# A change to a kernel

A Trainium2 kernel in Tile for eight cores. Each change is traced through the code before it is run; then its result is given, and at the end why.

## The inputs

From the reference program:

~~~python
kernel_name = 'mk_xattn_seq_d2_seqx_r2_0ebb34'
~~~

The reference program's inputs, by name, type and shape, before any split over the cores:

~~~text
x: bfloat16 [4, 2048, 512]
ctx_1024: bfloat16 [4, 77, 512]
L0_xattn_Wq: bfloat16 [512, 512]
L0_xattn_Wk: bfloat16 [512, 512]
L0_xattn_Wv: bfloat16 [512, 512]
L0_xattn_gamma_x: bfloat16 [512]
L0_xattn_beta_x: bfloat16 [512]
L0_xattn_gamma_f: bfloat16 [512]
L0_xattn_beta_f: bfloat16 [512]
L1_xattn_W_qkv: bfloat16 [1536, 512]
L1_xattn_b_qkv: bfloat16 [1536]
L1_xattn_W_o: bfloat16 [512, 512]
L1_xattn_b_o: bfloat16 [512]
L1_xattn_ln_gamma: bfloat16 [512]
L1_xattn_ln_beta: bfloat16 [512]
~~~

## The kernel

This version passes the check below.

~~~python
import numpy as np
import ml_dtypes
import concourse.bass as bass
import concourse.tile as tile
from concourse import mybir
from concourse.libnrt import (
    PhysicalAddress,
    get_dma_mask_from_physical,
    logical_to_physical_core_id,
)
BF = mybir.dt.bfloat16
F32 = mybir.dt.float32
AF = mybir.ActivationFunctionType
ALU = mybir.AluOpType
POOL = mybir.EngineType.Pool
SP = mybir.EngineType.SP
D = 512
NK = 77
SCALE = 1.0 / float(np.sqrt(32.0))
EPS = 1e-5
LO, HI = 2.0 ** -60, 2.0 ** 60
ORDER = """
    wu.13 xb.0 xb.1 xa.0 xa.1 cb xl.0 xl.1 xr.0 xr.1 ca pm.0 xn.0 cl xn.1 cr pme.0 cn tr.0.0 ct.0 tre.0.0 cte.0 ct.1
    xb.3 p.0.0.1 cte.1 xa.3 xb.2 p.0.0.0 xl.3 pe.0.0.1 xa.2 xr.3 xl.2 xn.3 k.0 xr.2 pe.0.0.0 xn.2 ke.0 pm.1 pme.1
    xb.5 s.0.1 tr.0.1 xb.4 e.0.1.0 e.0.1.3 xa.5 v.0 xa.4 tre.0.1 e.0.1.2 e.0.1.1 xl.4 s.0.0 ve.0:a xb.7 p.0.1.0 xb.6
    e.0.0.1 bv e.0.0.3 w.0.1.1 w.0.1.0 pe.0.1.0 xa.6 wr.0.1.1 p.0.1.1 xa.7 wn.0.1.1 xl.6 xl.7 wr.0.1.0 xr.6 wn.0.1.0
    xr.7 e.0.0.0 k.1 xn.6 pe.0.1.1 x1.1:p xn.7 w.0.0.0 e.0.0.2 ke.1 tr.0.3 xl.5 xr.4 xr.5 s.0.2 tre.0.3 v.1 e.0.2.0
    e.0.2.1 e.0.2.3 xn.5 w.0.2.0 | e.0.2.2 wr.0.0.0 p.0.3.1 xn.4 ve.1:a wr.0.2.0 wn.0.0.0 wn.0.2.0 s.0.3 pe.0.3.1:d
    w.0.2.1 e.0.3.2 p.0.3.0 e.0.3.3 wr.0.2.1 wn.0.2.1 e.0.3.0 x1.2 e.0.3.1 w.0.3.1 pe.0.3.0 w.0.0.1 wr.0.3.1 tr.0.2
    wn.0.3.1 wr.0.0.1 s.0.6 tre.0.2 w.0.3.0 e.0.6.3 bb e.0.6.2 e.0.6.0 wn.0.0.1 e.0.6.1 wr.0.3.0 p.0.2.0 x1.0
    wn.0.3.0 bo x1.3:p w.0.6.0 pe.0.2.0:d s.0.7 p.0.2.1 wr.0.6.0 e.0.7.2 x1b.0 wn.0.6.0 e.0.7.0 e.0.7.1 tr.1.0
    e.0.7.3 x1b.2 pe.0.2.1:d w.0.6.1 tre.1.0:a w.0.7.0 wr.0.6.1 s.0.4 x1b.1 wr.0.7.0 wn.0.6.1 tr.1.1 e.0.4.3
    wn.0.7.0 x1.6 e.0.4.2 p.1.0.0 x1b.3 e.0.4.1 e.0.4.0 tre.1.1:a w.0.4.1 x1b.6 s.0.5 wr.0.4.1 wn.0.4.1 w.0.7.1
    pe.1.0.0 p.1.1.0 wr.0.7.1 e.0.5.2 wn.0.7.1 e.0.5.0 x1.7:p p.1.1.1 e.0.5.3 pe.1.1.0 e.0.5.1 w.0.5.1 x1b.7
    pe.1.1.1:d tr.1.3 w.0.5.0 wr.0.5.1 tre.1.3 s.1.3 p.1.0.1 wr.0.5.0 e.1.3.1 wn.0.5.1 e.1.3.3 wn.0.5.0 e.1.3.2 x1.5
    p.1.3.0 pe.1.0.1 x1b.5 e.1.3.0 w.1.3.1 pe.1.3.0 s.1.2 wr.1.3.1 wn.1.3.1 w.1.3.0 e.1.2.1 p.1.3.1 e.1.2.0 wr.1.3.0
    wn.1.3.0 e.1.2.3 e.1.2.2 w.1.2.0 pe.1.3.1 t2.3 wr.1.2.0 w.1.2.1 wn.1.2.0 t2e.3 s.1.0 wr.1.2.1 w.0.4.0 wn.1.2.1
    e.1.0.3 o.3 e.1.0.1 wr.0.4.0 wn.0.4.0 e.1.0.0 e.1.0.2 x1.4:p t2.2 oa.3 w.1.0.0 t2e.2 w.1.0.1 wr.1.0.0 s.1.1 ob.3
    x1b.4 o.2 e.1.1.2 wn.1.0.0 e.1.1.1 og.3 wr.1.0.1 wn.1.0.1 e.1.1.0 tr.1.2 e.1.1.3 oa.2 ol.3 w.1.1.0 tre.1.2:a
    w.1.1.1 ob.2 s.1.6 wr.1.1.1 t2.0 og.2 or.3 e.1.6.1 wn.1.1.1 p.1.2.1 t2e.0:d ol.2 e.1.6.2 on.3 e.1.6.0 wr.1.1.0
    ga.3 o.0 or.2 pe.1.2.1 wn.1.1.0 gb.3 e.1.6.3 on.2 t2.1 oa.0 w.1.6.1 ga.2:p t2e.1 w.1.6.0 s.1.7 wr.1.6.1 ob.0 o.1
    e.1.7.1 wr.1.6.0 gb.2:p og.0 wn.1.6.1 e.1.7.3 wn.1.6.0 ol.0 e.1.7.0 p.1.2.0 oa.1 or.0 e.1.7.2 on.0 w.1.7.0 ob.1
    pe.1.2.0 ga.0:p t2.6 w.1.7.1 wr.1.7.0 t2e.6:d s.1.5 og.1 wn.1.7.0 o.6 ol.1 wr.1.7.1 e.1.5.0 gb.0 or.1 wn.1.7.1
    e.1.5.2 on.1 e.1.5.3 t2.7 oa.6 e.1.5.1 ga.1:p w.1.5.1 t2e.7 s.1.4 ob.6 w.1.5.0 wr.1.5.1 e.1.4.3 gb.1:p og.6 o.7
    wn.1.5.1 ol.6 wr.1.5.0 e.1.4.2 wn.1.5.0 or.6 e.1.4.1 w.1.4.1 on.6 e.1.4.0 t2.5 oa.7 ga.6:p t2e.5 w.1.4.0
    wr.1.4.1 ob.7 o.5 wr.1.4.0 gb.6:p og.7 wn.1.4.1 ol.7 fl.0 or.7 on.7 wn.1.4.0 ga.7:p fl.1 t2.4 oa.5 t2e.4 gb.7
    o.4 ob.5 og.5 ol.5 oa.4 or.5 on.5 ob.4 ga.5 og.4 gb.5 ol.4 or.4 on.4 ga.4 gb.4
"""
def input_shard_spec():
    return {}
def kernel(tc, ins, outs):
    nc = tc.nc
    out = outs[0][:, :, :].flatten_outer_dims()
    x = ins["x"][:, :, :].flatten_outer_dims()
    ctx = ins["ctx_1024"][:, :, :].flatten_outer_dims()
    out_v = out[:, :].rearrange("(r p c) d -> c p r d", r=8, p=128)
    ident_np = np.eye(128, dtype=np.float32).astype(ml_dtypes.bfloat16)
    ident_d = nc.inline_tensor(ident_np, name="ident_c")
    from contextlib import ExitStack
    with ExitStack() as es, ExitStack() as es_main:
        const = es.enter_context(tc.tile_pool(name="const", bufs=1))
        wk = es_main.enter_context(tc.tile_pool(name="work", bufs=2))
        sm = es_main.enter_context(tc.tile_pool(name="small", bufs=4))
        ps_m = es_main.enter_context(tc.tile_pool(name="ps_m", bufs=2, space=bass.MemoryType.PSUM))
        ps_s = es_main.enter_context(tc.tile_pool(name="ps_s", bufs=4, space=bass.MemoryType.PSUM))
        ps_o = es_main.enter_context(tc.tile_pool(name="ps_o", bufs=2, space=bass.MemoryType.PSUM))
        pid = nc.sync.partition_id()
        def ctile(shape, name, dt=BF):
            return const.tile(shape, dt, name=name)
        ident = ctile([128, 128], "ident")
        ctx_sb = ctile([NK, D], "ctx_sb")
        prm = ctile([16, 128], "prm")
        prb = ctile([12, 128], "prb")
        x_sb = ctile([128, 8, D], "x_sb")
        w0 = {n: ctile([128, 4, D], n) for n in ("Wk", "Wq", "Wv")}
        wqkvT = ctile([128, 4, 3 * D], "wqkvT")
        woT = ctile([128, 4, D], "woT")
        bo_b = ctile([128, D], "bo_b")
        bo2 = ctile([128, D], "bo2", F32)
        warm = ctile([128, D], "warm")
        g_b = ctile([128, D], "g_b")
        b_b = ctile([128, D], "b_b")
        xr = x[bass.ds(pid * 1024, 1024), :].rearrange("(p c) d -> p c d", p=128)
        def wload(eng, n):
            eng.dma_start(out=w0[n][:], in_=ins["L0_xattn_" + n][:, :].rearrange("(j p) d -> p j d", p=128))
        def xload(c0, c1):
            nc.sync.dma_start(out=x_sb[:, c0:c1, :], in_=xr[:, c0:c1, :])
        nc.scalar.dma_start(out=ident[:], in_=ident_d[:, :])
        vecs = [("L0_xattn_gamma_f", 8), ("L0_xattn_beta_f", 12), ("L0_xattn_gamma_x", 0), ("L0_xattn_beta_x", 4)]
        for n, k in vecs:
            nc.scalar.dma_start(out=prm[k:k + 4, :], in_=ins[n][:].rearrange("(j p) -> j p", p=128))
        nc.scalar.preload_act_table_set("natural_log_exp_and_others")
        xload(0, 1)
        xload(1, 2)
        nc.sync.dma_start(out=ctx_sb[:], in_=ctx[bass.ds((pid // 2) * NK, NK), :])
        wload(nc.sync, "Wq")
        wload(nc.sync, "Wk")
        xload(2, 4)
        wload(nc.sync, "Wv")
        nc.sync.dma_start(out=prb[:], in_=ins["L1_xattn_b_qkv"][:].rearrange("(j p) -> j p", p=128))
        xload(4, 8)
        nc.sync.dma_start_transpose(out=wqkvT[:], in_=ins["L1_xattn_W_qkv"][:, :])
        nc.sync.dma_start_transpose(out=woT[:], in_=ins["L1_xattn_W_o"][:, :])
        nc.sync.dma_start(out=bo_b[:], in_=ins["L1_xattn_b_o"][:].partition_broadcast(128))
        for t, n in ((g_b, "L1_xattn_ln_gamma"), (b_b, "L1_xattn_ln_beta")):
            nc.sync.dma_start(out=t[:], in_=ins[n][:].partition_broadcast(128))
        eps_t = ctile([128, 1], "eps_t", F32)
        nc.vector.memset(eps_t[:], EPS)
        nc.vector.memset(warm[:], 0.0)
        recv = [ctile([128, 7, D + 2 * (c == 7)], f"recv{c}") for c in range(8)]
        nc.gpsimd.memset(recv[7][:, :, D:], 1.0)
        cK = [ctile([128, 4, 96], f"cK{l}") for l in range(2)]
        kT = [ctile([128, 4, 96], f"kT{l}") for l in range(2)]
        vp = [ctile([128, 4, 2, 2, 33], f"vp{l}") for l in range(2)]
        vr = [ctile([128, 4, 4, 33], f"vr{l}") for l in range(2)]
        for l in range(2):
            nc.gpsimd.memset(cK[l][:, :, NK:96], 0.0)
            nc.gpsimd.memset(kT[l][:, :, NK:96], 0.0)
            nc.gpsimd.memset(vp[l][:], 0.0)
            nc.gpsimd.memset(vr[l][:], 0.0)
            for gi in range(2):
                nc.gpsimd.memset(vp[l][64 * gi:64 * gi + 64, :, :, gi, 32], 1.0)
            for g in range(4):
                nc.gpsimd.memset(vr[l][32 * g:32 * g + 13, :, g, 32], 1.0)
        def affine(eng, dst, src, g, b):
            if eng == "act":
                kw = {}
                if g is not None:
                    kw["scale"] = g
                if b is not None:
                    kw["bias"] = b
                nc.scalar.activation(out=dst, in_=src, func=AF.Identity if kw else AF.Copy, **kw)
            elif g is not None:
                nc.vector.tensor_scalar(out=dst, in0=src, scalar1=g, scalar2=b, op0=ALU.mult, op1=ALU.add)
            elif b is not None:
                nc.vector.tensor_scalar(out=dst, in0=src, scalar1=b, scalar2=None, op0=ALU.add)
            else:
                nc.vector.tensor_copy(out=dst, in_=src)
        prmT = ctile([128, 28], "prmT", F32)
        def col(k, j):
            return None if k is None else prmT[:, 4 * k + j:4 * k + j + 1]
        GX, BX, GF, BFc, BQ, BK, BV = range(7)
        def wsl(l, kind, j, c0, c1):
            if l == 0:
                return w0["W" + kind][:, j, c0:c1]
            o = {"q": 0, "k": D, "v": 2 * D}[kind]
            return wqkvT[:, j, o + c0:o + c1]
        N = 256
        fn = ctile([NK, D], "fn")
        rden = ctile([128, 2, 8, 4, 4], "rden", F32)
        bvb = ctile([128, 4, 128], "bvb")
        V = {}
        def new(key, shape, dt=BF, pool=wk, bufs=2, tag=None):
            nm = tag or key.split()[0]
            V[key] = pool.tile(shape, dt, name=nm, tag=nm, bufs=bufs)
            return V[key]
        def eng(default):
            return {"a": "act", "d": "dve", "p": "pool", "": default}[V["eng"]]
        def vec(default):
            return {"dve": nc.vector, "pool": nc.gpsimd}[eng(default)]
        def mm(key, shape, dt=F32):
            V[key] = ps_m.tile(shape, dt, name="m_" + key.split()[0], tag="mm")
            return V[key]
        def ln_steps(pre, key, src, p):
            def bn():
                nc.vector.bn_stats(out=new(f"{pre}_st {key}", [p, 6], F32, sm, 4)[:], in_=src())
            def ag():
                nc.vector.bn_aggr(out=new(f"{pre}_mv {key}", [p, 2], F32, sm, 4)[:], in_=V[f"{pre}_st {key}"][:])
            def ln():
                nc.scalar.activation(out=new(f"{pre}_ln {key}", [p, 1], F32, sm, 4)[:],
                                     in_=V[f"{pre}_mv {key}"][:, 1:2], func=AF.Ln, bias=eps_t[:p, :], scale=1.0)
            def rs():
                nc.scalar.activation(out=new(f"{pre}_rs {key}", [p, 1], F32, sm, 4)[:],
                                     in_=V[f"{pre}_ln {key}"][:], func=AF.Exp, scale=-0.5)
            return bn, ag, ln, rs
        def ln_apply(pre, key, out, src):
            nc.vector.tensor_scalar(out=out[:], in0=src, scalar1=V[f"{pre}_mv {key}"][:, 0:1],
                                    scalar2=V[f"{pre}_rs {key}"][:, 0:1], op0=ALU.subtract, op1=ALU.mult)
        def warmup(n):
            for _ in range(n):
                w = ps_m.tile([128, 512], F32, name="warm_ps", tag="mm")
                nc.tensor.matmul(w[:], warm[:, 0:128], warm[:], start=True, stop=True)
        def pm(k):
            src, n = ((prm, 16), (prb, 12))[k]
            nc.tensor.transpose(mm(f"pp {k}", [128, 16], BF)[:, 0:n], src[:], ident[0:n, 0:n])
        def pme(k):
            n = (16, 12)[k]
            nc.vector.tensor_copy(out=prmT[:, 16 * k:16 * k + n], in_=V[f"pp {k}"][:, 0:n])
        cb, ca, cl, cr = ln_steps("c", "0", lambda: ctx_sb[:], NK)
        def cn():
            ln_apply("c", "0", fn, ctx_sb[:])
        def ct(l):
            pt = mm(f"pt {l}", [128, 4, NK + 1], BF)
            for j in range(4):
                nc.tensor.transpose(pt[:, j, 0:NK], (fn, ctx_sb)[l][:, j * 128:(j + 1) * 128], ident[0:NK, 0:NK])
        def cte(l):
            pt = V[f"pt {l}"]
            if l == 0:
                for j in range(4):
                    affine(eng("act"), cK[l][:, j, 0:NK], pt[:, j, 0:NK], col(GF, j), col(BFc, j))
            else:
                affine("dve", cK[l][:, :, 0:NK], pt[:, :, 0:NK], None, None)
        def k(l):
            pk = mm(f"pk {l}", [128, 4, NK])
            for g in range(4):
                for j in range(4):
                    nc.tensor.matmul(pk[:, g, :], wsl(l, "k", j, g * 128, g * 128 + 128), cK[l][:, j, 0:NK],
                                     start=(j == 0), stop=(j == 3))
        def ke(l):
            pk = V[f"pk {l}"]
            if l == 0:
                affine("dve", kT[l][:, :, 0:NK], pk[:], None, None)
            else:
                for g in range(4):
                    affine("dve", kT[l][:, g, 0:NK], pk[:, g, :], None, col(BK, g))
        def v(l):
            pv = mm(f"pv {l}", [96, 512])
            for j in range(4):
                nc.tensor.matmul(pv[:], cK[l][:, j, :], wsl(l, "v", j, 0, D), start=(j == 0), stop=(j == 3))
        def ve(l):
            pv = V[f"pv {l}"]
            for gi in range(2):
                affine(eng("dve"), vp[l][64 * gi:64 * gi + 64, :, :, gi, 0:32].rearrange("q r p e -> q p r e"),
                       pv[0:64, :].rearrange("q (p gi r e) -> q p gi r e", p=2, gi=2, r=4)[:, :, gi, :, :], None, None)
            for g in range(4):
                affine(eng("dve"), vr[l][32 * g:32 * g + 32, :, g, 0:32],
                       pv[64:96, 128 * g:128 * g + 128].rearrange("q (r e) -> q r e", r=4), None, None)
        def bv():
            for j in range(4):
                nc.vector.tensor_copy(out=bvb[:, j, :], in_=col(BV, j).broadcast_to([128, 128]))
        def bb():
            pb = mm("pb 0", [128, 512])
            for j in range(4):
                nc.tensor.matmul(pb[:], bvb[:, j, :], woT[:, j, :], start=(j == 0), stop=(j == 3))
        def bo():
            nc.vector.tensor_tensor(out=bo2[:], in0=V["pb 0"][:], in1=bo_b[:], op=ALU.add)
        xs = [ln_steps("x", str(t), lambda t=t: x_sb_t(t), 128) for t in range(8)]
        def x_sb_t(t):
            return x_sb[:, t, :]
        def xb(t):
            xs[t][0]()
        def xa(t):
            xs[t][1]()
        def xl(t):
            xs[t][2]()
        def xr_(t):
            xs[t][3]()
        def xn(t):
            ln_apply("x", str(t), new(f"xn{t % 2} {t}", [128, D], bufs=3), x_sb[:, t, :])
        def tr(l, c):
            pt = mm(f"ptr{l} {c}", [128, 4, N], BF)
            for j in range(4):
                for t in (2 * c, 2 * c + 1):
                    src = V[f"xn{t % 2} {t}"] if l == 0 else V[f"x1_{t % 2} {t}"]
                    nc.tensor.transpose(pt[:, j, t % 2 * 128:t % 2 * 128 + 128], src[:, j * 128:(j + 1) * 128], ident[:])
        def tre(l, c):
            pt, dst = V[f"ptr{l} {c}"], new(f"T{l} {c}", [128, 4, N], bufs=3)
            if l == 0:
                for j in range(4):
                    affine("dve", dst[:, j, :], pt[:, j, :], col(GX, j), col(BX, j))
            else:
                for j in (0, 2):
                    affine(eng("dve"), dst[:, j:j + 2, :], pt[:, j:j + 2, :], None, None)
        def p(l, c, h):
            pq = mm(f"pq{l}{h} {c}", [128, 2, N])
            for g in range(2):
                for j in range(4):
                    o = (2 * h + g) * 128
                    nc.tensor.matmul(pq[:, g, :], wsl(l, "q", j, o, o + 128), V[f"T{l} {c}"][:, j, :],
                                     start=(j == 0), stop=(j == 3))
        def pe(l, c, h):
            pq = V[f"pq{l}{h} {c}"]
            qT = new(f"qT{l}{h} {c}", [128, 2, N], bufs=3)
            if l == 0:
                affine(eng("act"), qT[:], pq[:], None, None)
            else:
                for g in range(2):
                    affine(eng("act"), qT[:, g, :], pq[:, g, :], None, col(BQ, 2 * h + g))
        def s(l, t):
            q = [V[f"qT{l}{h} {t // 2}"] for h in range(2)]
            cs = slice(t % 2 * 128, t % 2 * 128 + 128)
            ss = V["s", l, t] = [ps_s.tile([128, 3, 128], F32, name="s") for _ in range(4)]
            for pr in range(2):
                for gi in range(2):
                    for r in range(4):
                        rows = slice(32 * r, 32 * r + 32)
                        nc.tensor.matmul(ss[r][64 * gi:64 * gi + 64, pr, :], kT[l][rows, 2 * pr + gi, 0:64],
                                         q[pr][rows, gi, cs], start=True, stop=True,
                                         tile_position=(32 * r, 64 * gi), skip_group_check=True)
            for g in range(4):
                for r in range(4):
                    rows = slice(32 * r, 32 * r + 32)
                    nc.tensor.matmul(ss[r][32 * g:32 * g + 32, 2, :], kT[l][rows, g, 64:96], q[g // 2][rows, g % 2, cs],
                                     start=True, stop=True, tile_position=(32 * r, 32 * g), skip_group_check=True)
        def e(l, t, r):
            nc.scalar.activation(out=new(f"P{r} {l} {t}", [128, 3, 128], bufs=4)[:], in_=V["s", l, t][r][:],
                                 func=AF.Exp, scale=SCALE)
        def w(l, t, h):
            o = V["o", l, t, h] = ps_o.tile([128, 2, 4, 33], F32, name="o")
            for i in range(2):
                r = 2 * h + i
                P = V[f"P{r} {l} {t}"]
                of = o[:, i, :, :].rearrange("q g e -> q (g e)")
                nc.tensor.matmul(of, P[:, 2, :], vr[l][:, r, :, :].rearrange("q g e -> q (g e)"),
                                 start=True, stop=False, skip_group_check=True)
                for pr in range(2):
                    nc.tensor.matmul(of[:, 66 * pr:66 * pr + 66], P[:, pr, :],
                                     vp[l][:, r, pr, :, :].rearrange("q g e -> q (g e)"),
                                     start=False, stop=True, skip_group_check=True)
        def wr(l, t, h):
            nc.vector.reciprocal(out=rden[:, l, t, 2 * h:2 * h + 2, :], in_=V["o", l, t, h][:, :, :, 32])
        def wn(l, t, h):
            y = V[f"y{l} {t}"] if f"y{l} {t}" in V else new(f"y{l} {t}", [128, D], bufs=4)
            nc.vector.tensor_tensor(out=y[:].rearrange("q (g r e) -> q r g e", g=4, r=4)[:, 2 * h:2 * h + 2, :, :],
                                    in0=V["o", l, t, h][:, :, :, 0:32],
                                    in1=rden[:, l, t, 2 * h:2 * h + 2, :].unsqueeze(3).broadcast_to([128, 2, 4, 32]),
                                    op=ALU.mult)
        def x1(t):
            vec("dve").tensor_tensor(out=new(f"x1_{t % 2} {t}", [128, D], bufs=3)[:], in0=V[f"y0 {t}"][:],
                                    in1=x_sb[:, t, :], op=ALU.add)
        def x1b(t):
            nc.gpsimd.tensor_tensor(out=new(f"x1b {t}", [128, D], bufs=4)[:], in0=V[f"x1_{t % 2} {t}"][:],
                                    in1=bo2[:], op=ALU.add)
        def t2(t):
            pt = mm(f"pt2 {t}", [128, 4, 128], BF)
            for j in range(4):
                nc.tensor.transpose(pt[:, j, :], V[f"y1 {t}"][:, j * 128:(j + 1) * 128], ident[:])
        def t2e(t):
            affine(eng("act"), new(f"T2 {t}", [128, 4, 128], bufs=3)[:], V[f"pt2 {t}"][:], None, None)
        def o(t):
            po = mm(f"po {t}", [128, 512])
            for j in range(4):
                nc.tensor.matmul(po[:], V[f"T2 {t}"][:, j, :], woT[:, j, :], start=(j == 0), stop=(j == 3))
        def oa(t):
            nc.vector.tensor_tensor(out=new(f"xf {t}", [128, D], bufs=4)[:], in0=V[f"po {t}"][:],
                                    in1=V[f"x1b {t}"][:], op=ALU.add)
        fs = [ln_steps("f", str(t), lambda t=t: V[f"xf {t}"][:], 128) for t in range(8)]
        def ob(t):
            fs[t][0]()
        def og(t):
            fs[t][1]()
        def ol(t):
            fs[t][2]()
        def or_(t):
            fs[t][3]()
        def on(t):
            ln_apply("f", str(t), new(f"xfn {t}", [128, D], bufs=4), V[f"xf {t}"][:])
        def ga(t):
            vec("dve").tensor_tensor(
                out=new(f"xfg {t}", [128, D], bufs=3)[:], in0=V[f"xfn {t}"][:], in1=g_b[:], op=ALU.mult)
        fin = [ctile([128, D + 2 * (t == 7)], f"fin{t}") for t in range(8)]
        def gb(t):
            vec("dve").tensor_tensor(
                out=fin[t][:, 0:D], in0=V[f"xfg {t}"][:], in1=b_b[:], op=ALU.add)
            deliver(V["cc"], t, fin[t])
        def fl(part):
            flat = rden[:].rearrange("q l c r g -> q (l c r g)")
            c0, c1 = ((0, 240), (240, 256))[part]
            ge = sm.tile([128, 240], F32, name="ge")
            le = sm.tile([128, 240], F32, name="le")
            ok = V[f"ok {part}"] = sm.tile([128, 1], F32, name=f"ok{part}")
            nc.vector.tensor_scalar(out=ge[:, 0:c1 - c0], in0=flat[:, c0:c1], scalar1=LO, scalar2=None, op0=ALU.is_ge)
            nc.vector.scalar_tensor_tensor(out=le[:, 0:c1 - c0], in0=flat[:, c0:c1], scalar=HI,
                                           in1=ge[:, 0:c1 - c0], op0=ALU.is_le, op1=ALU.mult)
            nc.vector.tensor_reduce(out=ok[:], in_=le[:, 0:c1 - c0], axis=mybir.AxisListType.X, op=ALU.min)
            if part:
                nc.vector.tensor_tensor(out=fin[7][:, D:], in0=ok[:].broadcast_to([128, 2]),
                                        in1=V["ok 0"][:].broadcast_to([128, 2]), op=ALU.mult)
        def fallback():
            with tc.tile_pool(name="fb", bufs=1) as fp, tc.tile_pool(name="fb2", bufs=2) as fq, \
                    tc.tile_pool(name="fb_ps", bufs=2, space=bass.MemoryType.PSUM) as pp, tc.For_i(0, 64, 1) as i:
                def tl(shape, name, dt=BF):
                    return fp.tile(shape, dt, name="fb_" + name)
                def ps(shape, dt=F32):
                    return pp.tile(shape, dt, name="fb_ps_" + dt.name)
                def normalize(dst, src, n):
                    st = tl([n, 6], f"st{n}", F32)
                    mv = tl([n, 1, 2], f"mv{n}", F32)
                    ln = tl([n, 1], f"ln{n}", F32)
                    nc.vector.bn_stats(out=st[:], in_=src[:])
                    nc.vector.bn_aggr(out=mv[:, 0, :], in_=st[:])
                    nc.scalar.activation(out=ln[:], in_=mv[:, :, 1], func=AF.Ln, bias=eps_t[:n, :], scale=1.0)
                    nc.scalar.activation(out=ln[:], in_=ln[:], func=AF.Exp, scale=-0.5)
                    nc.vector.tensor_scalar(out=dst[:], in0=src[:], scalar1=mv[:, 0, 0:1], scalar2=ln[:, 0:1],
                                            op0=ALU.subtract, op1=ALU.mult)
                def tr(src, n, name, g=None, b=None):
                    pt = ps([128, 4, 128], BF)
                    dst = tl([128, 4, n], name)
                    for j in range(4):
                        nc.tensor.transpose(pt[:, j, 0:n], src[:, j * 128:(j + 1) * 128], ident[0:n, 0:n])
                        affine("dve", dst[:, j, :], pt[:, j, 0:n], col(g, j), col(b, j))
                    return dst
                def dims(l, kind, srcT, n, b):
                    pq = ps([128, 4, 128])
                    dst = tl([128, 4, n], "d" + kind)
                    for g in range(4):
                        for j in range(4):
                            nc.tensor.matmul(pq[:, g, 0:n], wsl(l, kind, j, g * 128, g * 128 + 128), srcT[:, j, :],
                                             start=(j == 0), stop=(j == 3))
                        affine("dve", dst[:, g, :], pq[:, g, 0:n], None, col(b, g))
                    return dst
                def attend(l, xT, cT):
                    qT = dims(l, "q", xT, 128, BQ if l else None)
                    kk = dims(l, "k", cT, NK, BK if l else None)
                    pv = ps([128, 512])
                    for j in range(4):
                        nc.tensor.matmul(pv[0:NK, :], cT[:, j, :], wsl(l, "v", j, 0, D), start=(j == 0), stop=(j == 3))
                    v = tl([NK, D], "v")
                    nc.vector.tensor_copy(out=v[:], in_=pv[0:NK, :])
                    y = tl([128, D], "y")
                    for h in range(16):
                        g, r = divmod(h, 4)
                        rows = slice(32 * r, 32 * r + 32)
                        s = ps([128, 512])
                        nc.tensor.matmul(s[:, 0:NK], qT[rows, g, :], kk[rows, g, :], start=True, stop=True,
                                         tile_position=(32 * r, 0))
                        m = fq.tile([128, 3], F32, name="fb_m")
                        nc.vector.tensor_reduce(out=m[:, 0:1], in_=s[:, 0:NK], axis=mybir.AxisListType.X, op=ALU.max)
                        nc.vector.tensor_scalar(out=m[:, 0:1], in0=m[:, 0:1], scalar1=-SCALE, scalar2=None, op0=ALU.mult)
                        p = fq.tile([128, NK], BF, name="fb_p")
                        nc.scalar.activation(out=p[:], in_=s[:, 0:NK], func=AF.Exp, bias=m[:, 0:1], scale=SCALE)
                        nc.vector.tensor_reduce(out=m[:, 1:2], in_=p[:], axis=mybir.AxisListType.X, op=ALU.add)
                        nc.vector.reciprocal(out=m[:, 2:3], in_=m[:, 1:2])
                        pt = ps([128, 4, 128], BF)
                        nc.tensor.transpose(pt[0:NK, 0, :], p[:], ident[:])
                        pT = fq.tile([NK, 128], BF, name="fb_pT")
                        nc.vector.tensor_copy(out=pT[:], in_=pt[0:NK, 0, :])
                        o = ps([128, 512])
                        nc.tensor.matmul(o[:, 0:32], pT[:], v[:, 32 * h:32 * h + 32], start=True, stop=True)
                        nc.vector.tensor_scalar(out=y[:, 32 * h:32 * h + 32], in0=o[:, 0:32], scalar1=m[:, 2:3],
                                                scalar2=None, op0=ALU.mult)
                    return y
                xt, ct = tl([128, D], "x"), tl([NK, D], "c")
                nc.sync.dma_start(out=xt[:], in_=x[bass.ds(i * 128, 128), :])
                nc.sync.dma_start(out=ct[:], in_=ctx[bass.ds((i // 16) * NK, NK), :])
                xn, cn = tl([128, D], "xn"), tl([NK, D], "cn")
                normalize(xn, xt, 128)
                normalize(cn, ct, NK)
                y = attend(0, tr(xn, 128, "xT", GX, BX), tr(cn, NK, "cT", GF, BFc))
                x1 = tl([128, D], "x1")
                nc.vector.tensor_tensor(out=x1[:], in0=y[:], in1=xt[:], op=ALU.add)
                y = attend(1, tr(x1, 128, "xT"), tr(ct, NK, "cT"))
                yT = tr(y, 128, "xT")
                po = ps([128, 512])
                for j in range(4):
                    nc.tensor.matmul(po[:], yT[:, j, :], woT[:, j, :], start=(j == 0), stop=(j == 3))
                xf = tl([128, D], "xf")
                nc.vector.tensor_tensor(out=xf[:], in0=x1[:], in1=bo2[:], op=ALU.add)
                nc.vector.tensor_tensor(out=xf[:], in0=po[:], in1=xf[:], op=ALU.add)
                normalize(xn, xf, 128)
                nc.vector.tensor_tensor(out=xn[:], in0=xn[:], in1=g_b[:], op=ALU.mult)
                nc.vector.tensor_tensor(out=xn[:], in0=xn[:], in1=b_b[:], op=ALU.add)
                nc.sync.dma_start(out=out[bass.ds(i * 128, 128), :], in_=xn[:])
        def deliver(cc, c, f):
            nc.sync.dma_start(out=out_v[c, :, 0, :], in_=f[:, 0:D])
            for arm in tc.SwitchCoreId([POOL, SP], n=256):
                rank = arm.logical % 8
                base = arm.logical - rank
                node = arm.node_id_4 & 1
                phys = [logical_to_physical_core_id(base + r, node, trn_type="TRN2") for r in range(8)]
                dst = PhysicalAddress.from_phys(phys[0])
                masks = [get_dma_mask_from_physical(phys[r], phys[0]) for r in range(8)]
                if rank == 0:
                    cc.wait_entry_barrier(synchronizes=[recv[c][:]])
                    cc.wait_inc(cc.sems[c], sum(bin(k).count("1") for k in masks[1:]), acquire=[recv[c][:]])
                    nc.sync.dma_start(out=out_v[c, :, 1:8, :], in_=recv[c][:, :, 0:D])
                else:
                    cc.remote_dma(recv[c][:, rank - 1, :], f[:], remote_sem=cc.sems[c], pid=dst.pnc,
                                  routing_id=dst.rid, dma_engine_mask=masks[rank])
        STEP = dict(wu=warmup, pm=pm, pme=pme, cb=cb, ca=ca, cl=cl, cr=cr, cn=cn, ct=ct, cte=cte, k=k, ke=ke, v=v, ve=ve,
                    bv=bv, bb=bb, bo=bo, xb=xb, xa=xa, xl=xl, xr=xr_, xn=xn, tr=tr, tre=tre, p=p, pe=pe, s=s, e=e, w=w,
                    wr=wr, wn=wn, x1=x1, x1b=x1b, t2=t2, t2e=t2e, o=o, oa=oa, ob=ob, og=og, ol=ol, on=on, ga=ga,
                    gb=gb, fl=fl)
        STEP["or"] = or_
        def run(order):
            for tok in order.split():
                call, _, V["eng"] = tok.partition(":")
                name, *args = call.split(".")
                STEP[name](*map(int, args))
        MAN = {mybir.EngineType.PE, mybir.EngineType.Activation, mybir.EngineType.DVE}
        first, second = ORDER.split("|")
        with tc.manual_schedule(engines=MAN):
            run(first)
        with tc.collective(replica_groups=[list(range(8))], shared_outs=[r[:] for r in recv], sems=8) as cc, \
                tc.manual_schedule(engines=MAN):
            V["cc"] = cc
            run(second)
        fl8 = ctile([128, 8], "fl8")
        okall = ctile([128, 1], "okall")
        one = ctile([128, 1], "one")
        cnt = ctile([1, 1], "cnt", mybir.dt.int32)
        nc.vector.memset(one[:], 1.0)
        nc.vector.tensor_copy(out=fl8[:, 1:8], in_=recv[7][:, :, D])
        nc.vector.tensor_copy(out=fl8[:, 0:1], in_=fin[7][:, D:D + 1])
        nc.vector.tensor_reduce(out=okall[:], in_=fl8[:], axis=mybir.AxisListType.X, op=ALU.min)
        pc = ps_m.tile([1, 1], F32, name="pc", tag="mm")
        nc.tensor.matmul(pc[:], okall[:], one[:], start=True, stop=True)
        nc.vector.tensor_copy(out=cnt[:], in_=pc[:])
        n_ok = nc.values_load(cnt[0:1, 0:1], min_val=0, max_val=128)
        es_main.close()
        with tc.If(n_ok < 128):
            fallback()
~~~

## The check

Each version is built for the chip and then run in the instruction-level simulator with its race detector on. The run must end, and the outputs must be finite and agree with the reference within bounds. A version can fail by a data race, a semaphore race, a deadlock, NaN or inf, wrong values, a read of memory that it has not written, or a refusal by the build. The simulator fills memory that was never written with NaN and refuses most reads of bytes that still belong to an earlier tile. Tile gives a tile its slot at its first write; tiles of one tag take their slots in the order in which the code first writes them, while other ready work may be reordered; a deadlock over slots is found when the kernel is built.

## Change 1, to the kernel above

~~~diff
--- before.py
+++ after.py
@@ -20,31 +20,31 @@
 EPS = 1e-5
 LO, HI = 2.0 ** -60, 2.0 ** 60
 ORDER = """
-    wu.13 xb.0 xb.1 xa.0 xa.1 cb xl.0 xl.1 xr.0 xr.1 ca pm.0 xn.0 cl xn.1 cr pme.0 cn tr.0.0 ct.0 tre.0.0 cte.0 ct.1
-    xb.3 p.0.0.1 cte.1 xa.3 xb.2 p.0.0.0 xl.3 pe.0.0.1 xa.2 xr.3 xl.2 xn.3 k.0 xr.2 pe.0.0.0 xn.2 ke.0 pm.1 pme.1
-    xb.5 s.0.1 tr.0.1 xb.4 e.0.1.0 e.0.1.3 xa.5 v.0 xa.4 tre.0.1 e.0.1.2 e.0.1.1 xl.4 s.0.0 ve.0:a xb.7 p.0.1.0 xb.6
-    e.0.0.1 bv e.0.0.3 w.0.1.1 w.0.1.0 pe.0.1.0 xa.6 wr.0.1.1 p.0.1.1 xa.7 wn.0.1.1 xl.6 xl.7 wr.0.1.0 xr.6 wn.0.1.0
-    xr.7 e.0.0.0 k.1 xn.6 pe.0.1.1 x1.1:p xn.7 w.0.0.0 e.0.0.2 ke.1 tr.0.3 xl.5 xr.4 xr.5 s.0.2 tre.0.3 v.1 e.0.2.0
-    e.0.2.1 e.0.2.3 xn.5 w.0.2.0 | e.0.2.2 wr.0.0.0 p.0.3.1 xn.4 ve.1:a wr.0.2.0 wn.0.0.0 wn.0.2.0 s.0.3 pe.0.3.1:d
-    w.0.2.1 e.0.3.2 p.0.3.0 e.0.3.3 wr.0.2.1 wn.0.2.1 e.0.3.0 x1.2 e.0.3.1 w.0.3.1 pe.0.3.0 w.0.0.1 wr.0.3.1 tr.0.2
-    wn.0.3.1 wr.0.0.1 s.0.6 tre.0.2 w.0.3.0 e.0.6.3 bb e.0.6.2 e.0.6.0 wn.0.0.1 e.0.6.1 wr.0.3.0 p.0.2.0 x1.0
-    wn.0.3.0 bo x1.3:p w.0.6.0 pe.0.2.0:d s.0.7 p.0.2.1 wr.0.6.0 e.0.7.2 x1b.0 wn.0.6.0 e.0.7.0 e.0.7.1 tr.1.0
-    e.0.7.3 x1b.2 pe.0.2.1:d w.0.6.1 tre.1.0:a w.0.7.0 wr.0.6.1 s.0.4 x1b.1 wr.0.7.0 wn.0.6.1 tr.1.1 e.0.4.3
-    wn.0.7.0 x1.6 e.0.4.2 p.1.0.0 x1b.3 e.0.4.1 e.0.4.0 tre.1.1:a w.0.4.1 x1b.6 s.0.5 wr.0.4.1 wn.0.4.1 w.0.7.1
-    pe.1.0.0 p.1.1.0 wr.0.7.1 e.0.5.2 wn.0.7.1 e.0.5.0 x1.7:p p.1.1.1 e.0.5.3 pe.1.1.0 e.0.5.1 w.0.5.1 x1b.7
-    pe.1.1.1:d tr.1.3 w.0.5.0 wr.0.5.1 tre.1.3 s.1.3 p.1.0.1 wr.0.5.0 e.1.3.1 wn.0.5.1 e.1.3.3 wn.0.5.0 e.1.3.2 x1.5
-    p.1.3.0 pe.1.0.1 x1b.5 e.1.3.0 w.1.3.1 pe.1.3.0 s.1.2 wr.1.3.1 wn.1.3.1 w.1.3.0 e.1.2.1 p.1.3.1 e.1.2.0 wr.1.3.0
-    wn.1.3.0 e.1.2.3 e.1.2.2 w.1.2.0 pe.1.3.1 t2.3 wr.1.2.0 w.1.2.1 wn.1.2.0 t2e.3 s.1.0 wr.1.2.1 w.0.4.0 wn.1.2.1
-    e.1.0.3 o.3 e.1.0.1 wr.0.4.0 wn.0.4.0 e.1.0.0 e.1.0.2 x1.4:p t2.2 oa.3 w.1.0.0 t2e.2 w.1.0.1 wr.1.0.0 s.1.1 ob.3
-    x1b.4 o.2 e.1.1.2 wn.1.0.0 e.1.1.1 og.3 wr.1.0.1 wn.1.0.1 e.1.1.0 tr.1.2 e.1.1.3 oa.2 ol.3 w.1.1.0 tre.1.2:a
-    w.1.1.1 ob.2 s.1.6 wr.1.1.1 t2.0 og.2 or.3 e.1.6.1 wn.1.1.1 p.1.2.1 t2e.0:d ol.2 e.1.6.2 on.3 e.1.6.0 wr.1.1.0
-    ga.3 o.0 or.2 pe.1.2.1 wn.1.1.0 gb.3 e.1.6.3 on.2 t2.1 oa.0 w.1.6.1 ga.2:p t2e.1 w.1.6.0 s.1.7 wr.1.6.1 ob.0 o.1
-    e.1.7.1 wr.1.6.0 gb.2:p og.0 wn.1.6.1 e.1.7.3 wn.1.6.0 ol.0 e.1.7.0 p.1.2.0 oa.1 or.0 e.1.7.2 on.0 w.1.7.0 ob.1
-    pe.1.2.0 ga.0:p t2.6 w.1.7.1 wr.1.7.0 t2e.6:d s.1.5 og.1 wn.1.7.0 o.6 ol.1 wr.1.7.1 e.1.5.0 gb.0 or.1 wn.1.7.1
-    e.1.5.2 on.1 e.1.5.3 t2.7 oa.6 e.1.5.1 ga.1:p w.1.5.1 t2e.7 s.1.4 ob.6 w.1.5.0 wr.1.5.1 e.1.4.3 gb.1:p og.6 o.7
-    wn.1.5.1 ol.6 wr.1.5.0 e.1.4.2 wn.1.5.0 or.6 e.1.4.1 w.1.4.1 on.6 e.1.4.0 t2.5 oa.7 ga.6:p t2e.5 w.1.4.0
-    wr.1.4.1 ob.7 o.5 wr.1.4.0 gb.6:p og.7 wn.1.4.1 ol.7 fl.0 or.7 on.7 wn.1.4.0 ga.7:p fl.1 t2.4 oa.5 t2e.4 gb.7
-    o.4 ob.5 og.5 ol.5 oa.4 or.5 on.5 ob.4 ga.5 og.4 gb.5 ol.4 or.4 on.4 ga.4 gb.4
+    wu.13 xb.0 xb.1 xa.0 xa.1 cb xl.0 xl.1 xr.0 xr.1 ca pm.0 xn.0 cl pme.0 xn.1 cr cn tr.0.0 ct.0 tre.0.0 cte.0 ct.1
+    xb.2 p.0.0.0 cte.1 xa.2 xb.3 xl.2 k.0 pe.0.0.0 xa.3 xr.2 xl.3 ke.0 pm.1 xr.3 xn.2 p.0.0.1 xn.3 pme.1 xb.5 tr.0.1
+    xb.4 pe.0.0.1 xa.5 s.0.0 xa.4 tre.0.1 xl.5 xl.4 v.0 xr.5 e.0.0.3 e.0.0.2 xn.5 xr.4 e.0.0.0 p.0.1.0 xb.7 e.0.0.1
+    xg.5 ve.0:a xb.6 s.0.1 pe.0.1.0:d xh.5 e.0.1.1 xa.6 xn.4 w.0.0.1 e.0.1.0 xa.7 p.0.1.1 xg.4 xl.7 wr.0.0.1 e.0.1.2
+    wn.0.0.1 xr.7 xl.6 xn.7 e.0.1.3 w.0.1.0 k.1 xh.4 pe.0.1.1 wr.0.1.0 wn.0.1.0 xr.6 s.0.3 ke.1 xg.7 w.0.1.1 td.2
+    e.0.3.3 w.0.0.0 xn.6 e.0.3.0 v.1 wr.0.1.1 wr.0.0.0 e.0.3.1 wn.0.1.1 xg.6 e.0.3.2 wn.0.0.0 x1.1 w.0.3.0 ve.1:a
+    w.0.3.1 x1.0 xh.7 s.0.2 wr.0.3.0 wr.0.3.1 wn.0.3.0 tr.1.0 wn.0.3.1 e.0.2.1 xh.6 p.0.2.0 e.0.2.0 tre.1.0 e.0.2.2
+    e.0.2.3 x1.3:p w.0.2.0 td.3 pe.0.2.0:d p.0.2.1 wr.0.2.0 wn.0.2.0 w.0.2.1 pe.0.2.1 p.1.0.1 wr.0.2.1 wn.0.2.1
+    x1.2:p s.0.5 pe.1.0.1:d p.1.0.0 lw | e.0.5.0 e.0.5.1 x1b.0 e.0.5.2 w.0.5.0 e.0.5.3 tr.1.1 wr.0.5.0 x1b.3
+    pe.1.0.0 wn.0.5.0 w.0.5.1 tre.1.1 s.0.4 p.0.3.0 x1b.2 e.0.4.2 wr.0.5.1 wn.0.5.1 e.0.4.0 x1.5 e.0.4.1 p.1.1.1
+    x1b.1 e.0.4.3 pe.0.3.0 s.1.1 x1b.5 pe.1.1.1:d w.0.4.0 e.1.1.2 w.0.4.1 e.1.1.1 wr.0.4.0 p.1.1.0 wn.0.4.0 e.1.1.3
+    wr.0.4.1 e.1.1.0 wn.0.4.1 w.1.1.1 x1.4 pe.1.1.0 s.1.0 wr.1.1.1 x1b.4 w.1.1.0 wn.1.1.1 e.1.0.2 p.0.3.1 e.1.0.1
+    wr.1.1.0 wn.1.1.0 e.1.0.3 e.1.0.0 t2.1 pe.0.3.1 w.1.0.1 t2e.1:d s.1.2 w.1.0.0 wr.1.0.1 e.1.2.1 o.1 wn.1.0.1
+    e.1.2.0 wr.1.0.0 e.1.2.2 wn.1.0.0 e.1.2.3 w.1.2.0 oa.1 t2.0 s.0.6 t2e.0:d w.1.2.1 e.0.6.3 tr.1.2 ob.1 e.0.6.0
+    o.0 e.0.6.2 wr.1.2.1 og.1 e.0.6.1 wn.1.2.1 ol.1 wr.1.2.0 tre.1.2:a wn.1.2.0 w.0.6.0 s.1.3 oa.0 w.0.6.1 or.1
+    wr.0.6.0 e.1.3.0 ob.0 p.1.2.1 e.1.3.3 wr.0.6.1 e.1.3.2 wn.0.6.0 e.1.3.1 og.0 t2.2 on.1 ol.0 w.1.3.1 wn.0.6.1
+    pe.1.2.1 ga.1:p s.0.7 t2e.2:d or.0 w.1.3.0 e.0.7.1 on.0 p.1.2.0 e.0.7.2 x1.6:p wr.1.3.0 wr.1.3.1 e.0.7.0
+    wn.1.3.0 wn.1.3.1 e.0.7.3 w.0.7.0 ga.0 pe.1.2.0 gb.1:p t2.3 wr.0.7.0 w.0.7.1 gb.0 t2e.3 s.1.4 wn.0.7.0 wr.0.7.1
+    x1b.6 o.2 wn.0.7.1 e.1.4.0 e.1.4.1 x1.7 e.1.4.3 tr.1.3 x1b.7 e.1.4.2 oa.2 w.1.4.0 tre.1.3:a w.1.4.1 ob.2 s.1.5
+    wr.1.4.1 o.3 og.2 e.1.5.2 wn.1.4.1 wr.1.4.0 ol.2 e.1.5.1 wn.1.4.0 e.1.5.0 p.1.3.1 oa.3 or.2 e.1.5.3 on.2 p.1.3.0
+    ob.3 pe.1.3.1 ga.2 og.3 t2.4 gb.2 pe.1.3.0 w.1.5.0 t2e.4:d w.1.5.1 ol.3 s.1.7 or.3 wr.1.5.0 wr.1.5.1 o.4 on.3
+    e.1.7.3 wn.1.5.0 e.1.7.0 ga.3 e.1.7.1 wn.1.5.1 gb.3:p e.1.7.2 oa.4 t2.5 s.1.6 t2e.5 ob.4 w.1.7.0 w.1.7.1 e.1.6.2
+    og.4 wr.1.7.0 o.5 ol.4 wr.1.7.1 e.1.6.3 wn.1.7.0 wn.1.7.1 or.4 e.1.6.0 on.4 w.1.6.1 e.1.6.1 oa.5 t2.7 ga.4:p
+    w.1.6.0 t2e.7 wr.1.6.1 ob.5 wr.1.6.0 o.7 og.5 gb.4 ol.5 wn.1.6.0 or.5 wn.1.6.1 on.5 t2.6 oa.7 t2e.6 ga.5 ob.7
+    o.6 gb.5 og.7 fl.0 ol.7 or.7 on.7 oa.6 ga.7:p fl.1 ob.6 gb.7 og.6 ol.6 or.6 on.6 ga.6 gb.6
 """
 def input_shard_spec():
     return {}
@@ -76,7 +76,8 @@
         wqkvT = ctile([128, 4, 3 * D], "wqkvT")
         woT = ctile([128, 4, D], "woT")
         bo_b = ctile([128, D], "bo_b")
-        bo2 = ctile([128, D], "bo2", F32)
+        gx_b = ctile([128, D], "gx_b")
+        bx_b = ctile([128, D], "bx_b")
         warm = ctile([128, D], "warm")
         g_b = ctile([128, D], "g_b")
         b_b = ctile([128, D], "b_b")
@@ -99,11 +100,9 @@
         wload(nc.sync, "Wv")
         nc.sync.dma_start(out=prb[:], in_=ins["L1_xattn_b_qkv"][:].rearrange("(j p) -> j p", p=128))
         xload(4, 8)
+        for t, n in ((gx_b, "L0_xattn_gamma_x"), (bx_b, "L0_xattn_beta_x")):
+            nc.sync.dma_start(out=t[:], in_=ins[n][:].partition_broadcast(128))
         nc.sync.dma_start_transpose(out=wqkvT[:], in_=ins["L1_xattn_W_qkv"][:, :])
-        nc.sync.dma_start_transpose(out=woT[:], in_=ins["L1_xattn_W_o"][:, :])
-        nc.sync.dma_start(out=bo_b[:], in_=ins["L1_xattn_b_o"][:].partition_broadcast(128))
-        for t, n in ((g_b, "L1_xattn_ln_gamma"), (b_b, "L1_xattn_ln_beta")):
-            nc.sync.dma_start(out=t[:], in_=ins[n][:].partition_broadcast(128))
         eps_t = ctile([128, 1], "eps_t", F32)
         nc.vector.memset(eps_t[:], EPS)
         nc.vector.memset(warm[:], 0.0)
@@ -148,7 +147,6 @@
         N = 256
         fn = ctile([NK, D], "fn")
         rden = ctile([128, 2, 8, 4, 4], "rden", F32)
-        bvb = ctile([128, 4, 128], "bvb")
         V = {}
         def new(key, shape, dt=BF, pool=wk, bufs=2, tag=None):
             nm = tag or key.split()[0]
@@ -225,15 +223,6 @@
             for g in range(4):
                 affine(eng("dve"), vr[l][32 * g:32 * g + 32, :, g, 0:32],
                        pv[64:96, 128 * g:128 * g + 128].rearrange("q (r e) -> q r e", r=4), None, None)
-        def bv():
-            for j in range(4):
-                nc.vector.tensor_copy(out=bvb[:, j, :], in_=col(BV, j).broadcast_to([128, 128]))
-        def bb():
-            pb = mm("pb 0", [128, 512])
-            for j in range(4):
-                nc.tensor.matmul(pb[:], bvb[:, j, :], woT[:, j, :], start=(j == 0), stop=(j == 3))
-        def bo():
-            nc.vector.tensor_tensor(out=bo2[:], in0=V["pb 0"][:], in1=bo_b[:], op=ALU.add)
         xs = [ln_steps("x", str(t), lambda t=t: x_sb_t(t), 128) for t in range(8)]
         def x_sb_t(t):
             return x_sb[:, t, :]
@@ -247,6 +236,20 @@
             xs[t][3]()
         def xn(t):
             ln_apply("x", str(t), new(f"xn{t % 2} {t}", [128, D], bufs=3), x_sb[:, t, :])
+        def xg(t):
+            nc.gpsimd.tensor_tensor(out=new(f"xg {t}", [128, D], F32, bufs=1)[:], in0=V[f"xn{t % 2} {t}"][:], in1=gx_b[:],
+                                    op=ALU.mult)
+        def xh(t):
+            c = t // 2
+            d = V[f"xh {c}"] if f"xh {c}" in V else new(f"xh {c}", [128, 2, D])
+            nc.gpsimd.tensor_tensor(out=d[:, t % 2, :], in0=V[f"xg {t}"][:], in1=bx_b[:], op=ALU.add)
+        def td(c):
+            nc.sync.dma_start_transpose(out=new(f"TD {c}", [128, 8, 128])[:],
+                                        in_=V[f"xh {c}"][:].rearrange("p t d -> p (t d)"))
+        def lw():
+            nc.sync.dma_start_transpose(out=woT[:], in_=ins["L1_xattn_W_o"][:, :])
+            for t, n in ((bo_b, "L1_xattn_b_o"), (g_b, "L1_xattn_ln_gamma"), (b_b, "L1_xattn_ln_beta")):
+                nc.sync.dma_start(out=t[:], in_=ins[n][:].partition_broadcast(128))
         def tr(l, c):
             pt = mm(f"ptr{l} {c}", [128, 4, N], BF)
             for j in range(4):
@@ -254,7 +257,7 @@
                     src = V[f"xn{t % 2} {t}"] if l == 0 else V[f"x1_{t % 2} {t}"]
                     nc.tensor.transpose(pt[:, j, t % 2 * 128:t % 2 * 128 + 128], src[:, j * 128:(j + 1) * 128], ident[:])
         def tre(l, c):
-            pt, dst = V[f"ptr{l} {c}"], new(f"T{l} {c}", [128, 4, N], bufs=3)
+            pt, dst = V[f"ptr{l} {c}"], new(f"T{l} {c}", [128, 4, N], bufs=2)
             if l == 0:
                 for j in range(4):
                     affine("dve", dst[:, j, :], pt[:, j, :], col(GX, j), col(BX, j))
@@ -266,8 +269,11 @@
             for g in range(2):
                 for j in range(4):
                     o = (2 * h + g) * 128
-                    nc.tensor.matmul(pq[:, g, :], wsl(l, "q", j, o, o + 128), V[f"T{l} {c}"][:, j, :],
-                                     start=(j == 0), stop=(j == 3))
+                    if l == 0 and f"TD {c}" in V:
+                        out_, src = pq[:, g, :].rearrange("q (t n) -> q t n", t=2), V[f"TD {c}"][:, j::4, :]
+                    else:
+                        out_, src = pq[:, g, :], V[f"T{l} {c}"][:, j, :]
+                    nc.tensor.matmul(out_, wsl(l, "q", j, o, o + 128), src, start=(j == 0), stop=(j == 3))
         def pe(l, c, h):
             pq = V[f"pq{l}{h} {c}"]
             qT = new(f"qT{l}{h} {c}", [128, 2, N], bufs=3)
@@ -320,13 +326,15 @@
                                     in1=x_sb[:, t, :], op=ALU.add)
         def x1b(t):
             nc.gpsimd.tensor_tensor(out=new(f"x1b {t}", [128, D], bufs=4)[:], in0=V[f"x1_{t % 2} {t}"][:],
-                                    in1=bo2[:], op=ALU.add)
+                                    in1=bo_b[:], op=ALU.add)
         def t2(t):
             pt = mm(f"pt2 {t}", [128, 4, 128], BF)
             for j in range(4):
                 nc.tensor.transpose(pt[:, j, :], V[f"y1 {t}"][:, j * 128:(j + 1) * 128], ident[:])
         def t2e(t):
-            affine(eng("act"), new(f"T2 {t}", [128, 4, 128], bufs=3)[:], V[f"pt2 {t}"][:], None, None)
+            dst = new(f"T2 {t}", [128, 4, 128], bufs=3)
+            for j in range(4):
+                affine(eng("act"), dst[:, j, :], V[f"pt2 {t}"][:, j, :], None, col(BV, j))
         def o(t):
             po = mm(f"po {t}", [128, 512])
             for j in range(4):
@@ -356,8 +364,8 @@
         def fl(part):
             flat = rden[:].rearrange("q l c r g -> q (l c r g)")
             c0, c1 = ((0, 240), (240, 256))[part]
-            ge = sm.tile([128, 240], F32, name="ge")
-            le = sm.tile([128, 240], F32, name="le")
+            ge = sm.tile([128, 240], F32, name="ge", bufs=1)
+            le = sm.tile([128, 240], F32, name="le", bufs=1)
             ok = V[f"ok {part}"] = sm.tile([128, 1], F32, name=f"ok{part}")
             nc.vector.tensor_scalar(out=ge[:, 0:c1 - c0], in0=flat[:, c0:c1], scalar1=LO, scalar2=None, op0=ALU.is_ge)
             nc.vector.scalar_tensor_tensor(out=le[:, 0:c1 - c0], in0=flat[:, c0:c1], scalar=HI,
@@ -440,12 +448,12 @@
                 x1 = tl([128, D], "x1")
                 nc.vector.tensor_tensor(out=x1[:], in0=y[:], in1=xt[:], op=ALU.add)
                 y = attend(1, tr(x1, 128, "xT"), tr(ct, NK, "cT"))
-                yT = tr(y, 128, "xT")
+                yT = tr(y, 128, "xT", None, BV)
                 po = ps([128, 512])
                 for j in range(4):
                     nc.tensor.matmul(po[:], yT[:, j, :], woT[:, j, :], start=(j == 0), stop=(j == 3))
                 xf = tl([128, D], "xf")
-                nc.vector.tensor_tensor(out=xf[:], in0=x1[:], in1=bo2[:], op=ALU.add)
+                nc.vector.tensor_tensor(out=xf[:], in0=x1[:], in1=bo_b[:], op=ALU.add)
                 nc.vector.tensor_tensor(out=xf[:], in0=po[:], in1=xf[:], op=ALU.add)
                 normalize(xn, xf, 128)
                 nc.vector.tensor_tensor(out=xn[:], in0=xn[:], in1=g_b[:], op=ALU.mult)
@@ -468,7 +476,7 @@
                     cc.remote_dma(recv[c][:, rank - 1, :], f[:], remote_sem=cc.sems[c], pid=dst.pnc,
                                   routing_id=dst.rid, dma_engine_mask=masks[rank])
         STEP = dict(wu=warmup, pm=pm, pme=pme, cb=cb, ca=ca, cl=cl, cr=cr, cn=cn, ct=ct, cte=cte, k=k, ke=ke, v=v, ve=ve,
-                    bv=bv, bb=bb, bo=bo, xb=xb, xa=xa, xl=xl, xr=xr_, xn=xn, tr=tr, tre=tre, p=p, pe=pe, s=s, e=e, w=w,
+                    xb=xb, xa=xa, xl=xl, xr=xr_, xn=xn, xg=xg, xh=xh, td=td, lw=lw, tr=tr, tre=tre, p=p, pe=pe, s=s, e=e, w=w,
                     wr=wr, wn=wn, x1=x1, x1b=x1b, t2=t2, t2e=t2e, o=o, oa=oa, ob=ob, og=og, ol=ol, on=on, ga=ga,
                     gb=gb, fl=fl)
         STEP["or"] = or_
@@ -477,7 +485,7 @@
                 call, _, V["eng"] = tok.partition(":")
                 name, *args = call.split(".")
                 STEP[name](*map(int, args))
-        MAN = {mybir.EngineType.PE, mybir.EngineType.Activation, mybir.EngineType.DVE}
+        MAN = {mybir.EngineType.PE, mybir.EngineType.Activation, mybir.EngineType.DVE, SP}
         first, second = ORDER.split("|")
         with tc.manual_schedule(engines=MAN):
             run(first)
~~~

### Trace

1. The diff, in order.
   - `ORDER` is rewritten. `xg`, `xh`, `td`, `lw` are new tokens. `bv`, `bb`, `bo`, `tr.0.2`, `tr.0.3` and their `tre` are gone.
   - `bo2` (F32, 2 KiB) goes. `gx_b` and `bx_b` (1 KiB each) come, loaded on SP before the `wqkvT` transpose.
   - The loads of `woT`, `bo_b`, `g_b`, `b_b` move from the prologue into `lw()`.
   - `bvb` and `bv/bb/bo` are removed.
   - `xg` (tag xg, F32, 1 slot), `xh` (tag xh, 2 slots) and `td` (tag TD, 2 slots) are added.
   - `T{l}` goes from 3 slots to 2. `p` reads `TD` for layer 0 where it exists.
   - `x1b` and the fallback add `bo_b`. `t2e` and the fallback's `yT` add `col(BV, j)`.
   - `ge`, `le` go to one slot. `STEP` is updated and SP joins `MAN`.

2. Algebra of the bias move. Formerly bo2 = b_v·Wo + b_o. Now `t2e` adds `col(BV, j)` to the transposed y, and `o` multiplies by `woT`. prmT columns 16..27 hold the 12 rows of `prb`; BV=6 gives columns 24..27, the last third of b_qkv. In `T2[:, j, :]` the partition is feature j*128+p, matching the column. `affine("act")` takes Identity with an F32 [128,1] bias; the dve branch is one add. `pme.1` stands in the second line, long before `t2e.1`. No use of `bo2` or `bvb` remains. The values agree, in the fallback too.

3. Layout of `td`. `xh c` is [128, 2, 512], flattened to [128, 1024]; the output is [128, 8, 128]. By the convention of `wqkvT` (block j, partition p holds column j*128+p), block b = 4t + j holds tile t's features j*128+p. `V["TD 2"][:, j::4, :]` takes blocks j and j+4, giving [128, 2, 128]. `out_` is `pq[:, g, :]` viewed as (t n), also [128, 2, 128], 256 columns of F32 in one bank with the row unchanged. Tokens fall at t%2*128, which is what `cs` in `s` reads. The element is bf16 and there are 128 rows. The Trainium skill asks for a 2-byte dtype, a multiple of 16 partitions, an SBUF destination and an HWDGE issuer; all hold. It does not state a limit on a transpose with an SBUF source for trn2, so that acceptance is a residual doubt.

4. Who writes what before the first read?
   - `xh 2`: `xh.5`, `xh.4`, then `td.2`, then `p.0.2.0`.
   - `xh 3`: `xh.7`, `xh.6`, then `td.3`, then `p.0.3.0`.
   - `"TD 1"` is never made, so `p.0.1.*` uses `T0 1` from `tre.0.1`.
   - `gx_b` and `bx_b` are loaded in the prologue. `lw` stands before `|`; `x1b`, `o`, `ga`, `gb` come after it.
   - `x_sb` tiles 4..7 are still loaded by `xload(4, 8)`.

   Each new name has its writer first.

5. Tag `xg` has one slot, yet the code order is `xg.7 ... xg.6 ... xh.7 ... xh.6`. Does `xg.6` wait on a read placed behind it? It waits for the release of `xg 7`, read by `xh.7`. Both run on Pool, and Pool is not in `MAN`. `xh.7` needs only `xg 7`, `bx_b` and the second xh slot, all available, so it is ready and may pass `xg.6`. `xh.6` and `td.3` follow. SP waits in `td.3` with nothing behind it that `xh.6` needs. No cycle.

6. Tag `x1b`, four slots, order 0,3,2,1,5,4,6,7. `x1b.5` finds all four held until `oa.1`. PE and DVE reach `oa.1` through `o.1`, `t2e.1` and `w.1.1.*`, none of which reads `x1b 5`. Later Pool work such as `ga.1:p` and `x1.6:p` is ready and may pass a blocked x1b. `x1.7` needs an x1_1 slot; that of tile 1 is free after `x1b.1`. The tag drains at `oa.1`, `oa.0`, `oa.2`, `oa.3`, all ahead of `oa.4`. Closed.

7. PSUM tag `mm`, two slots, by code order. First part, after the 13 tiles of `wu.13`: pp0, ptr0 0, pt0, pt1, pq00 0, pk0, pp1, pq01 0, ptr0 1, pv0, pq00 1, pq01 1, pk1, pv1, ptr1 0, pq00 2, pq01 2, pq11 0, pq10 0. Check that each third tile follows the reader of the first:
   - `cte.1` before `k.0`; `pe.0.0.0` before `pm.1`; `ke.0` before `p.0.0.1`; `ve.0` before `p.0.1.1`;
   - `pe.0.1.1` before `v.1`; `ve.1` before `p.0.2.0`; `tre.1.0` before `p.0.2.1`; `pe.0.2.1` before `p.1.0.0`.

   Second part:
   - `pe.1.0.1` before `tr.1.1`; `pe.1.1.1` before `p.0.3.1`; `oa.1` before `tr.1.2`; `oa.0` before `t2.2`;
   - `t2e.3` before `tr.1.3`; `tre.1.3` before `p.1.3.1`; `oa.7` before `o.6`.

   All hold.

8. Tags `s` (four) and `o` (two). Every `s` follows the fourth `e` of its predecessor: `e.0.0.1` before `s.0.1`, `e.1.2.3` before `s.0.6`, `e.1.7.2` before `s.1.6`. For `o`: `wn.0.0.1` before `w.0.1.1`, `wn.0.1.0` before `w.0.0.0`, `wn.1.2.0` before `w.0.6.0`, `wn.0.6.1` before `w.1.3.0`, `wn.1.7.1` before `w.1.6.0`. Banks stay at 2+4+2 = 8.

9. Does the new order read a q tile too early? `s.0.3` and `s.0.2` follow `pe.0.1.1`; `s.0.5` follows `pe.0.2.1`; `s.0.6` follows `pe.0.3.1`; `s.1.4` follows `pe.1.2.0`; `s.1.6` follows `pe.1.3.0`. `tr.1.2` follows `x1.5` and `x1.4`.

10. `T1` with two slots: `tre.1.2` needs the last read of `T1 0`, which is `p.1.0.0` before `|`. `tre.1.3` needs `p.1.1.0`, well before. `T2` has three slots: `t2e.3` follows `o.1`. The x_mv tag has four: `xa.5` follows `xn.0`, `xa.7` follows `xn.3`.

11. `fl`. Part 0 covers columns 0..239, including layer 1 tile 6 at 224..239; `wr.1.6.0` precedes `fl.0`. Part 1 covers layer 1 tile 7, written by `wr.1.7.*`. `fl.1` precedes `gb.7`, so the two flag columns travel with `fin[7]`. One slot for `ge` and `le` is safe because DVE's order has `fl.0` finish reading before `fl.1` writes, under Tile's own dependency.

12. SP in `MAN`. After `lw`, SP holds only the deliveries, in the order 1,0,2,3,4,5,7,6 on every core. Rank 0's SP may stop in `wait_inc` for tile 1, but no later compute in that block needs SP, and the other cores send tile 1 first too. All DMA transposes issue from SP, one stream, so the Trainium skill's warning about two transposing streams does not apply. Its warning about transposes beside remote writes concerns `woT`, issued before the collective block; Tile orders transposes against remote sends. How the builder treats a manual SP inside `SwitchCoreId` is not printed.

13. Space per partition: added xh 4, TD 4, xg 2, gx_b and bx_b 2 KiB, 12 in all. Removed: bo2 2, bvb 1, T 4, ge and le 5.6 KiB, 12.6 in all. Growth is not positive. In the fallback phase const shrinks by 1 KiB.

14. Weighing. No fault was found. The riskiest new access is `xg.6` on a one-slot tag ahead of `xh.7`; it closes because Pool is absent from `MAN = {..., SP}` and `xh.7` is ready. Next are the SBUF-source transpose and SP's manual order around the switch, both resting on builder behaviour not shown. A pass is forecast.

Verdict before the run: it passes the check (chance of passing: 80 in 100).

### Result

The version passed the check.

## Why change 1 passed

A near version failed with a data race:

~~~text
   bass_rust.RaceCondition: Serialization hazard on a cycle of cores: each core sends the next a remote DMA, all can be in flight at once, and on each core one crossbar transpose can be in flight together with the DMA that arrives and the one it sends.
   core 0 > core 1: I-646 (complete once core 1's semaphore $255 >= 10); core 1's transpose I-760 (complete once core 1's semaphore $113 >= 48)
   core 1 > core 0: I-646 (complete once core 0's semaphore $255 >= 10); core 0's transpose I-760 (complete once core 0's semaphore $113 >= 48)
~~~

From that version to this one:

~~~diff
--- before.py
+++ after.py
@@ -26,10 +26,10 @@
     xg.5 ve.0:a xb.6 s.0.1 pe.0.1.0:d xh.5 e.0.1.1 xa.6 xn.4 w.0.0.1 e.0.1.0 xa.7 p.0.1.1 xg.4 xl.7 wr.0.0.1 e.0.1.2
     wn.0.0.1 xr.7 xl.6 xn.7 e.0.1.3 w.0.1.0 k.1 xh.4 pe.0.1.1 wr.0.1.0 wn.0.1.0 xr.6 s.0.3 ke.1 xg.7 w.0.1.1 td.2
-    e.0.3.3 w.0.0.0 xn.6 e.0.3.0 v.1 wr.0.1.1 wr.0.0.0 e.0.3.1 wn.0.1.1 xg.6 | e.0.3.2 wn.0.0.0 x1.1 w.0.3.0 ve.1:a
+    e.0.3.3 w.0.0.0 xn.6 e.0.3.0 v.1 wr.0.1.1 wr.0.0.0 e.0.3.1 wn.0.1.1 xg.6 e.0.3.2 wn.0.0.0 x1.1 w.0.3.0 ve.1:a
     w.0.3.1 x1.0 xh.7 s.0.2 wr.0.3.0 wr.0.3.1 wn.0.3.0 tr.1.0 wn.0.3.1 e.0.2.1 xh.6 p.0.2.0 e.0.2.0 tre.1.0 e.0.2.2
     e.0.2.3 x1.3:p w.0.2.0 td.3 pe.0.2.0:d p.0.2.1 wr.0.2.0 wn.0.2.0 w.0.2.1 pe.0.2.1 p.1.0.1 wr.0.2.1 wn.0.2.1
-    x1.2:p s.0.5 pe.1.0.1:d p.1.0.0 lw e.0.5.0 e.0.5.1 x1b.0 e.0.5.2 w.0.5.0 e.0.5.3 tr.1.1 wr.0.5.0 x1b.3 pe.1.0.0
-    wn.0.5.0 w.0.5.1 tre.1.1 s.0.4 p.0.3.0 x1b.2 e.0.4.2 wr.0.5.1 wn.0.5.1 e.0.4.0 x1.5 e.0.4.1 p.1.1.1 x1b.1
-    e.0.4.3 pe.0.3.0 s.1.1 x1b.5 pe.1.1.1:d w.0.4.0 e.1.1.2 w.0.4.1 e.1.1.1 wr.0.4.0 p.1.1.0 wn.0.4.0 e.1.1.3
+    x1.2:p s.0.5 pe.1.0.1:d p.1.0.0 lw | e.0.5.0 e.0.5.1 x1b.0 e.0.5.2 w.0.5.0 e.0.5.3 tr.1.1 wr.0.5.0 x1b.3
+    pe.1.0.0 wn.0.5.0 w.0.5.1 tre.1.1 s.0.4 p.0.3.0 x1b.2 e.0.4.2 wr.0.5.1 wn.0.5.1 e.0.4.0 x1.5 e.0.4.1 p.1.1.1
+    x1b.1 e.0.4.3 pe.0.3.0 s.1.1 x1b.5 pe.1.1.1:d w.0.4.0 e.1.1.2 w.0.4.1 e.1.1.1 wr.0.4.0 p.1.1.0 wn.0.4.0 e.1.1.3
     wr.0.4.1 e.1.1.0 wn.0.4.1 w.1.1.1 x1.4 pe.1.1.0 s.1.0 wr.1.1.1 x1b.4 w.1.1.0 wn.1.1.1 e.1.0.2 p.0.3.1 e.1.0.1
     wr.1.1.0 wn.1.1.0 e.1.0.3 e.1.0.0 t2.1 pe.0.3.1 w.1.0.1 t2e.1:d s.1.2 w.1.0.0 wr.1.0.1 e.1.2.1 o.1 wn.1.0.1
@@ -365,6 +365,6 @@
             flat = rden[:].rearrange("q l c r g -> q (l c r g)")
             c0, c1 = ((0, 240), (240, 256))[part]
-            ge = sm.tile([128, 240], F32, name="ge")
-            le = sm.tile([128, 240], F32, name="le")
+            ge = sm.tile([128, 240], F32, name="ge", bufs=1)
+            le = sm.tile([128, 240], F32, name="le", bufs=1)
             ok = V[f"ok {part}"] = sm.tile([128, 1], F32, name=f"ok{part}")
             nc.vector.tensor_scalar(out=ge[:, 0:c1 - c0], in0=flat[:, c0:c1], scalar1=LO, scalar2=None, op0=ALU.is_ge)
~~~

The riskiest spot is where `|` sits. The change adds two crossbar transposes, `td.2` and `td.3`, and moves a third, the `woT` one, into `lw`. In the passing order all of them, with the `wqkvT` one, are traced before `tc.collective` opens.

The near version put `|` after `xg.6`, so `td.3` and `lw` were traced inside the block. Its message names a cycle of cores 0 and 1: each has I-646 going to the other while the receiver's transpose I-760 can be in flight. `deliver` sends only to rank 0, never from it to core 1, so I-646 is likely the collective's own ready signal; I-760 is likely `td.3` or the `woT` transpose. The message does not tie either to a source line.

The deciding rule comes from the message and the Trainium skill's page on hangs: remote writes, semaphore-only ones included, must not close a cycle with a transpose in flight on each core. In the near version the message has each core's I-760 able to be in flight both with the I-646 that arrives and with the one its own core sends. The token order `td.3` ... `lw |` traces every transpose ahead of the collective's signals, so the signals that a core sends can be ordered behind its transposes, and the detector reports no cycle. The earlier kernel was protected likewise: both its transposes stood in the prologue. Neither version's behaviour on a chip was run.

The trace in hindsight. The forecast was right. Step 12 decided it by setting transposes against the collective block, but it was incomplete. "concerns `woT`" is false: `td.2`, `td.3` and `wqkvT` are transposes too, and `td.3` was also inside the near version's block. "Tile orders transposes against remote sends" was used as the closing line, yet the near run shows that it is not enough by itself for transposes traced inside the block: there one can be in flight with the write that arrives and with the one its own core sends. What closes the passing version is that all four transposes are traced before the block opens. "Rank 0's SP may stop in `wait_inc`" is false: that call only declares the count, and the later `dma_start` reading `recv[c]` waits. The pass settles, for the build and simulator, the SBUF-source transpose and SP in `MAN`, both left as guesses on builder behaviour.

To carry over. When a change adds or moves DMA transposes in a kernel with a collective, check that each one is traced before the collective opens or is otherwise kept apart from the remote writes, counting the collective's own ready signals as remote writes and not only the visible sends.
